# A change to a kernel

A Trainium2 kernel in raw Bass. Each change is traced through the code before it is run; then its result is given, and at the end why.

## The inputs

The reference program's inputs, by name, type and shape:

~~~text
x: float32 [32, 128, 256]
ctx_1024: float32 [32, 128, 256]
g_xattn: float32 [1]
g_ffn: float32 [1]
L0_xattn_Wi: float32 [256, 256]
L0_xattn_bi: float32 [256]
L0_xattn_Wg: float32 [256, 256]
L0_xattn_bg: float32 [256]
L0_xattn_A: float32 [256, 256]
L0_xattn_Bm: float32 [256, 256]
L0_xattn_Wo: float32 [256, 256]
L0_xattn_bo: float32 [256]
L0_xattn_decay: float32 [1, 16, 1]
L0_ffn_W1: float32 [1024, 256]
L0_ffn_b1: float32 [1024]
L0_ffn_W2: float32 [256, 1024]
L0_ffn_b2: float32 [256]
~~~

## The kernel

This version passes the check below. Parts that the changes do not touch are left out, as marked.

~~~python
import concourse.bass as bass
from concourse import mybir
from contextlib import ExitStack
def build(nc, x_in, ctx_in, wsq_in, w1_in, w2_in, cols_in, rows_in, out):
    f32 = mybir.dt.float32
    f32r = mybir.dt.float32r
    f16 = mybir.dt.float16
    bf16 = mybir.dt.bfloat16
    i32 = mybir.dt.int32
    ALU = mybir.AluOpType
    ACT = mybir.ActivationFunctionType
    AX = mybir.AxisListType
    P = 128
    NC, _, TILES, D = x_in.shape
    K = D // P
    B = ctx_in.shape[3]
    T = ctx_in.shape[4]
    N = B * T
    F = w1_in.shape[2] // P
    PAIRS = F // 2
    LN_EPS, Q_EPS = 1e-5, 1e-5
    STATE_SCALE = 2.0 ** 4
    OUT_SCALE = 2.0 ** 12
    NORM_SCALE = 2.0 ** 10
    WEIGHT_TOP = 2.0 ** 8
    HIDDEN_TOP = 2.0 ** 13
    HIDDEN_BOUND = float(D)
    assert K == 2 and T * B * K <= 512 and TILES * P == N and F % 2 == 0 and NC % 2 == 0
    C_BI, C_BG, C_DECAY, C_B1 = 0, K, 2 * K, 3 * K
    C_GX, C_GF = 3 * K + F, 3 * K + F + 1
    NCOLS = 3 * K + F + 2
    WI, WG, BM, WA, WO = range(5)
    ctx = ExitStack()
    with ctx:
        def sb(name, shape, dt=f32):
            return ctx.enter_context(nc.sbuf_tensor(name, shape, dt))
        def sem(name):
            return ctx.enter_context(nc.semaphore(name))
# ... lines 39 to 46 left out
        w1_raw, w2_raw = sb("w1_raw", [P, K, F * P]), sb("w2_raw", [P, F, D])
        w1_q, w2_q = sb("w1_q", [P, K, F * P], bf16), sb("w2_q", [P, F, D], bf16)
        below = sb("below", [P, 2 * F * D])
        w_abs, unused = sb("w_abs", [P, 4, F * D // 2]), sb("unused", [P, 1])
        cols = sb("cols", [P, NCOLS])
        rows = sb("rows", [P, 2, D])
        bo_g, b2_g = sb("bo_g", [P, D]), sb("b2_g", [P, D])
        b1_s = sb("b1_s", [P, F])
        ident = sb("ident", [P, P])
        ones = sb("ones", [P, P])
        idle = sb("idle", [P, D], bf16)
        minus_half, eps = sb("minus_half", [P, TILES]), sb("eps", [P, TILES])
        mx = sb("mx", [P, 3])
        mx_t = sb("mx_t", [3, 1])
        mx_d = sb("mx_d", [3, 3])
        top = sb("top", [P, 3])
        pow2 = sb("pow2", [P, 3])
        inv = sb("inv", [P, 3])
        sc = sb("sc", [P, 8])
        S_A, S_CH, I_CH, S_WO, S_W1, S_H = (sc[:, n:n + 1] for n in range(6))
        gates = sb("gates", [P, 2])
        gate_sc = sb("gate_sc", [P, 2])
        gsum = sb("gsum", [P, 4])
        gpart = sb("gpart", [P, 2])
        thr = sb("thr", [P, 2])
        thr_n = sb("thr_n", [P, 2])
        x_norm = sb("x_norm", [P, 2, TILES, D])
        x_res = sb("x_res", [P, 2, TILES, D])
# ... lines 75 to 86 left out
        rest_hi, rest_lo = sb("rest_hi", [P, K, N], f32r), sb("rest_lo", [P, K, N], f32r)
        gate = sb("gate", [P, 2, K, N])
        state = sb("state", [P, 2, K, N])
        m_hi, m_lo = sb("m_hi", [P, K, B], f16), sb("m_lo", [P, K, B], f16)
        m_all = sb("m_all", [P, K, B])
        s_hi, s_lo = sb("s_hi", [P, K, N], f16), sb("s_lo", [P, K, N], f16)
        x_bo = sb("x_bo", [P, TILES, D])
        x1 = sb("x1", [P, TILES, D])
        x1_b2 = sb("x1_b2", [P, 2, TILES, D])
        st2, mv2 = sb("st2", [P, TILES, 6]), sb("mv2", [P, TILES, 2])
        ve2, rs2 = sb("ve2", [P, TILES]), sb("rs2", [P, TILES])
        xh2 = sb("xh2", [P, TILES, D])
        xt_hi = sb("xt_hi", [P, 2, K, N], f16)
        xt_lo = sb("xt_lo", [P, 2, K, N], f16)
        hid = sb("hid", [P, 2, 2, N])
        h_hi, h_lo = sb("h_hi", [P, F, N], f16), sb("h_lo", [P, F, N], f16)
        y = sb("y", [P, 2, TILES, D])
        def bank(name):
            return ctx.enter_context(nc.psum_tensor(name, [P, 512], f32))
# ... lines 106 to 108 left out
        y_ps, att_ps = bank("y_ps"), bank("att_ps")
        cols_in_s, rows_in_s = sem("cols_in_s"), sem("rows_in_s")
# ... lines 111 to 113 left out
        x_res_in = [sem("x_res_in0"), sem("x_res_in1")]
# ... lines 115 to 118 left out
        dve_prep = sem("dve_prep")
        act_prep = sem("act_prep")
        pool_prep = sem("pool_prep")
# ... lines 122 to 126 left out
        inp_sum, inp_set, inp_hi_set, inp_lo_set = sem("inp_sum"), sem("inp_set"), sem("inp_hi_set"), sem("inp_lo_set")
        gate_sum, gate_set = sem("gate_sum"), sem("gate_set")
        rest_set, rest_hi_set, rest_lo_set = sem("rest_set"), sem("rest_hi_set"), sem("rest_lo_set")
        m_hi_set, m_all_set, m_lo_set = sem("m_hi_set"), sem("m_all_set"), sem("m_lo_set")
        step_sum, state_set = sem("step_sum"), sem("state_set")
        s_hi_set, s_lo_set = sem("s_hi_set"), sem("s_lo_set")
        att_sum, x_bo_set, x1_set, x1_b2_set = sem("att_sum"), sem("x_bo_set"), sem("x1_set"), sem("x1_b2_set")
        stats2, mean2, vare2, rstd2, xh2_set = (sem(n) for n in ("stats2", "mean2", "vare2", "rstd2", "xh2_set"))
        xh2_t, xt_hi_set, xt_lo_set = sem("xh2_t"), sem("xt_hi_set"), sem("xt_lo_set")
        hid_sum, hid_set, h_hi_set, h_lo_set = sem("hid_sum"), sem("hid_set"), sem("h_hi_set"), sem("h_lo_set")
        y_sum, y_set = sem("y_sum"), sem("y_set")
        def number(q):
            return 2 * q[0] + q[1] if isinstance(q[0], int) else q[0] * 2 + q[1]
        def plus(q, d):
            return (q[0], q[1] + d)
        def upto(q, per=1, k=None):
            return number(q) * per + (per if k is None else k)
        def landed(q):
            return q[0] * 16 + (q[1] // 2 + 1) * 16
        def exists(q):
            return not isinstance(q[0], int) or 0 <= q[1] < NC
        HEAD, TAIL = 4, 4
        BODIES = NC + 2
        TURNS = (BODIES - HEAD - TAIL) // 2
        def run(eng, body):
            for n in range(HEAD):
                body((0, n))
            with eng.Fori(0, TURNS) as i:
                for u in range(2):
                    body((i, HEAD + u))
            for n in range(BODIES - TAIL, BODIES):
                body((0, n))
        def stages(c):
            if not isinstance(c[0], int):
                return plus(c, 2), plus(c, 1), c, plus(c, -1), plus(c, -2)
            return tuple(plus(c, d) if exists(plus(c, d)) else None for d in (2, 1, 0, -1, -2))
        TERNARY_AT = {(0, 5): (0,), (0, 6): (1,), (0, 7): (2,), (1, 0): (3,), (1, 1): (4,), (1, 3): (5,),
                      (1, 5): (6,), (1, 7): (7,)}
        HIDDEN_SLOTS = (0, 1, 2, 4)
        def quarter(w, n):
            size = F * D // QUARTERS
            return w[:, :, :].rearrange("p k n -> p (k n)")[:, n * size:(n + 1) * size]
        def below_of(n):
            size = F * D // QUARTERS
            return below[:, n * size:(n + 1) * size]
        def step_cols(j):
            return slice(j * B, (j + 1) * B)
        QUARTERS = 4
        PREP = ["zero", "keep", "mx", "mx_t", "mx_d", "bound", "top", "inv", "s_a", "sc", "a_lo", "bm_lo", "aw_lo", "gates_out",
                "gpart", "gmean", "thr", "thr_n"]
        PREP += [f"sign{n}" for n in range(2 * QUARTERS)]
        done = {name: n + 1 for n, name in enumerate(PREP)}
        PPREP = ["wi", "wg", "wo_scaled", "wo"] + [f"below{n}" for n in range(2 * QUARTERS)]
        pdone = {name: n + 1 for n, name in enumerate(PPREP)}
        APREP = ["gates", "wi", "wg", "a", "bm", "aw", "sums", "wo"]
# ... lines 182 to 185 left out
        def _(sp):
            def load_norm(q):
                if exists(plus(q, -2)):
                    sp.wait_ge(xh1_set, upto(plus(q, -2)))
                    sp.wait_ge(squared, upto(plus(q, -2)))
                sp.dma_start(x_norm[:, q[1] % 2, :, :], x_in[number(q)]).then_inc(x_norm_in[q[1] % 2], 16)
                sp.dma_start(cx[:, q[1] % 2, :, :, :], ctx_in[number(q)]).then_inc(cx_in[q[1] % 2], 16)
            load_norm((0, 0))
            for n in (WA, WG, BM):
                sp.dma_start(wsq[n][:, :, :], wsq_in[n]).then_inc(wsq_in_s[n], 16)
            load_norm((0, 1))
            sp.dma_start(rows[:, :, :], rows_in).then_inc(rows_in_s, 16)
            sp.dma_start(w1_raw[:, :, :], w1_in).then_inc(w1_in_s, 16)
            sp.dma_start(w2_raw[:, :, :], w2_in).then_inc(w2_in_s, 16)
            def store(q):
                sp.wait_ge(y_set, upto(q))
                sp.dma_start(out[number(q)], y[:, q[1] % 2, :, :]).then_inc(stored[q[1] % 2], 16)
            def body(c):
                norm, project, chain, attend, ffn = stages(c)
                if norm:
                    load_norm(norm)
                if chain:
                    if exists(plus(chain, -2)):
                        sp.wait_ge(x_bo_set, upto(plus(chain, -2)))
                    sp.dma_start(x_res[:, c[1] % 2, :, :], x_in[number(chain)]).then_inc(x_res_in[c[1] % 2], 16)
                if exists(plus(c, -3)):
                    store(plus(c, -3))
            run(sp, body)
            store((0, NC - 1))
            for par in range(2):
                sp.wait_ge(stored[par], NC // 2 * 16)
        @block.gpsimd
        def _(pool):
            nc.gpsimd.memset(idle[:, :], 0.0).then_inc(idle_set, 1)
            nc.gpsimd.memset(ident[:, :], 0.0).then_inc(const_set, 1)
            nc.gpsimd.memset(ones[:, :], 1.0).then_inc(const_set, 1)
            nc.gpsimd.memset(minus_half[:, :], -0.5)
            nc.gpsimd.memset(eps[:, :], LN_EPS).then_inc(const_set, 1)
            nc.gpsimd.memset(state[:, 1, :, N - B:N], 0.0).then_inc(const_set, 1)
            pool.wait_ge(const_set, 4)
            nc.gpsimd.affine_select(out=ident[:, :], in_=ident[:, :], compare_op=ALU.not_equal, fill=1.0,
                                    base=0, pattern=[[-1, P]], channel_multiplier=1).then_inc(const_set, 1)
            def rstd1_of(q):
                pool.wait_ge(mean1, upto(q))
                nc.gpsimd.tensor_tensor(ve1[:, :], mv1[:, :, 1], eps[:, :], ALU.add).then_inc(vare1, 1)
                pool.wait_ge(vare1, upto(q))
                if exists(plus(q, -1)):
                    pool.wait_ge(xh1_set, upto(plus(q, -1)))
                nc.gpsimd.tensor_tensor(rs1[:, :], ve1[:, :], minus_half[:, :], ALU.pow).then_inc(rstd1, 1)
            def low(name, whole, high, part):
                pool.wait_ge(act_prep, adone[name])
                high = high[:, :, :] if high.dtype == f16 else high[:, :, :].bitcast(f32)
                nc.gpsimd.tensor_tensor(part[:, :, :], whole[:, :, :], high, ALU.subtract).then_inc(pool_prep, 1)
            rstd1_of((0, 0))
            low("wi", wsq[WI], wi_hi, wi_lo)
            low("wg", wsq[WG], wg_hi, wg_lo)
            rstd1_of((0, 1))
            pool.wait_ge(dve_prep, done["sc"])
            nc.gpsimd.tensor_scalar(wo_scaled[:, :, :], wsq[WO][:, :, :], S_WO, None, ALU.mult).then_inc(pool_prep, 1)
            pool.wait_ge(pool_prep, pdone["wo_scaled"])
            def find_below(lo, hi):
                pool.wait_ge(dve_prep, done["thr_n"])
                for n in range(lo, hi):
                    w, piece = n // QUARTERS, n % QUARTERS
                    nc.gpsimd.tensor_scalar(below_of(n), quarter((w1_raw, w2_raw)[w], piece), thr_n[:, w:w + 1],
                                            None, ALU.is_lt).then_inc(pool_prep, 1)
            def body(c):
                norm, project, chain, attend, ffn = stages(c)
                if attend:
                    pool.wait_ge(x_res_in[attend[1] % 2], landed(attend))
                    if isinstance(c[0], int) and c[1] == 1:
                        pool.wait_ge(dve_prep, done["gates_out"])
                    if exists(plus(attend, -1)):
                        pool.wait_ge(x1_set, upto(plus(attend, -1)))
                    nc.gpsimd.tensor_tensor(x_bo[:, :, :], x_res[:, attend[1] % 2, :, :],
                                            bo_g[:, :].unsqueeze(1).to_broadcast([P, TILES, D]), ALU.add).then_inc(x_bo_set, 1)
                if norm:
                    rstd1_of(norm)
                if isinstance(c[0], int) and c[1] == 0:
                    low("wo", wo_scaled, wo_hi, wo_lo)
                    find_below(0, 6)
                if isinstance(c[0], int) and c[1] == 1:
                    find_below(6, 8)
                if attend:
                    pool.wait_ge(mean2, upto(attend))
                    nc.gpsimd.tensor_tensor(ve2[:, :], mv2[:, :, 1], eps[:, :], ALU.add).then_inc(vare2, 1)
                    pool.wait_ge(vare2, upto(attend))
                    nc.gpsimd.tensor_tensor(rs2[:, :], ve2[:, :], minus_half[:, :], ALU.pow).then_inc(rstd2, 1)
                    if exists(plus(attend, -2)):
                        pool.wait_ge(y_set, upto(plus(attend, -2)))
                    nc.gpsimd.tensor_tensor(x1_b2[:, attend[1] % 2, :, :], x1[:, :, :],
                                            b2_g[:, :].unsqueeze(1).to_broadcast([P, TILES, D]), ALU.add).then_inc(x1_b2_set, 1)
            run(pool, body)
        @block.scalar
        def _(act):
            act.dma_start(wsq[WI][:, :, :], wsq_in[WI]).then_inc(wsq_in_s[WI], 16)
            act.dma_start(cols[:, :], cols_in).then_inc(cols_in_s, 16)
            act.dma_start(wsq[WO][:, :, :], wsq_in[WO]).then_inc(wsq_in_s[WO], 16)
            act.wait_ge(const_set, 4)
            nc.scalar.activation(unused[:, :], ones[:, 0:1], ACT.Sigmoid)
            act.wait_ge(cols_in_s, 16)
            nc.scalar.activation(gates[:, :], cols[:, C_GX:C_GX + 2], ACT.Tanh).then_inc(act_prep, 1)
            def square(q):
                act.wait_ge(cx_in[q[1] % 2], landed(q))
                if exists(plus(q, -1)):
                    act.wait_ge(r_set, upto(plus(q, -1)))
                nc.scalar.activation(cx2[:, :, :, :], cx[:, q[1] % 2, :, :, :], ACT.Square).then_inc(squared, 1)
            square((0, 0))
            act.wait_ge(wsq_in_s[WI], 16)
            nc.scalar.copy(wi_hi[:, :, :], wsq[WI][:, :, :]).then_inc(act_prep, 1)
            act.wait_ge(wsq_in_s[WG], 16)
            nc.scalar.copy(wg_hi[:, :, :], wsq[WG][:, :, :]).then_inc(act_prep, 1)
            def ret_high(q):
                act.wait_ge(ret_set, upto(q))
                nc.scalar.copy(ret_hi[:, :, :], ret[:, :, :]).then_inc(ret_hi_set, 1)
            def inp_out(q):
                act.wait_ge(inp_sum, upto(q))
                for m in range(K):
                    last = nc.scalar.activation(inp[:, m, :], inp_ps[:, m * N:(m + 1) * N], ACT.Identity,
                                                bias=cols[:, C_BI + m:C_BI + m + 1])
                last.then_inc(inp_set, 1)
                act.wait_ge(inp_set, upto(q))
                nc.scalar.copy(inp_hi[:, :, :], inp[:, :, :]).then_inc(inp_hi_set, 1)
            def gate_out(q):
                act.wait_ge(gate_sum, upto(q))
                for m in range(K):
                    last = nc.scalar.activation(gate[:, q[1] % 2, m, :], ret_ps[:, m * N:(m + 1) * N], ACT.Sigmoid,
                                                bias=cols[:, C_BG + m:C_BG + m + 1])
                last.then_inc(gate_set, 1)
            def rest_high(q):
                act.wait_ge(rest_set, upto(q))
                nc.scalar.copy(rest_hi[:, :, :], rest[:, :, :]).then_inc(rest_hi_set, 1)
            def state_high(q):
                act.wait_ge(state_set, upto(q, T))
                nc.scalar.mul(s_hi[:, :, :], state[:, q[1] % 2, :, :], OUT_SCALE).then_inc(s_hi_set, 1)
            def normed_high(q):
                act.wait_ge(xh2_t, upto(q))
                nc.scalar.mul(xt_hi[:, q[1] % 2, :, :], att_ps[:, :].rearrange("p (k n) -> p k n", k=K), NORM_SCALE).then_inc(xt_hi_set, 1)
            def hidden(q, p):
                act.wait_ge(hid_sum, upto(q, PAIRS, p + 1))
                if p >= 2:
                    act.wait_ge(h_lo_set, upto(q, PAIRS, p - 1))
                elif exists(plus(q, -1)):
                    act.wait_ge(h_lo_set, upto(plus(q, -1), PAIRS, PAIRS + p - 1))
                for u in range(2):
                    last = nc.scalar.activation(hid[:, p % 2, u, :], hid_ps[p % 2][:, u * N:(u + 1) * N], ACT.Relu,
                                                bias=b1_s[:, 2 * p + u:2 * p + u + 1])
                last.then_inc(hid_set, 1)
            def hidden_high(q, p):
                act.wait_ge(hid_set, upto(q, PAIRS, p + 1))
                nc.scalar.copy(h_hi[:, 2 * p:2 * p + 2, :], hid[:, p % 2, :, :]).then_inc(h_hi_set, 1)
            def tanh_step(q, j):
                act.wait_ge(step_sum, upto(q, T, j + 1))
                nc.scalar.activation(state[:, q[1] % 2, :, step_cols(j)],
                                     pre_ps[q[1] % 2][:, :].rearrange("p (k n) -> p k n", k=K)[:, :, step_cols(j)],
                                     ACT.Tanh, scale=I_CH).then_inc(state_set, 1)
            def half_sum(n):
                w = (w1_raw[:, :, :].rearrange("p k n -> p (k n)") if n < 2 else
                     w2_raw[:, :, :].rearrange("p f n -> p (f n)"))
                act.wait_ge(w1_in_s if n < 2 else w2_in_s, 16)
                size = F * D // 2
                return nc.scalar.activation(w_abs[:, n, :], w[:, n % 2 * size:(n % 2 + 1) * size], ACT.Abs,
                                            accum_out=gsum[:, n:n + 1])
            def scaled_high(high, weight, by):
                act.wait_ge(wsq_in_s[weight], 16)
                nc.scalar.mul(high[:, :, :], wsq[weight][:, :, :], by).then_inc(act_prep, 1)
            ret_high((0, 0))
            square((0, 1))
            act.wait_ge(dve_prep, done["s_a"])
            scaled_high(a_hi, WA, S_A)
            inp_out((0, 0))
            act.wait_ge(dve_prep, done["sc"])
            scaled_high(bm_hi, BM, S_CH)
            scaled_high(aw_hi, WA, S_CH)
            gate_out((0, 0))
            rest_high((0, 0))
            half_sum(0)
            half_sum(1)
            def body(c):
                norm, project, chain, attend, ffn = stages(c)
                peeled = c[1] if isinstance(c[0], int) else None
                if attend:
                    state_high(attend)
                for j in range(T):
                    if chain:
                        tanh_step(chain, j)
                    if j == 1 and project:
                        ret_high(project)
                    if j in HIDDEN_SLOTS and ffn:
                        hidden(ffn, HIDDEN_SLOTS.index(j))
                        hidden_high(ffn, HIDDEN_SLOTS.index(j))
                    if j == 3 and project:
                        inp_out(project)
                    if j == 5:
                        if project:
                            gate_out(project)
                        if norm:
                            square(norm)
                    if j == 6:
                        if project:
                            rest_high(project)
                        if attend:
                            normed_high(attend)
                    if peeled == 0:
                        if j == 0:
                            half_sum(2)
                        if j == 1:
                            half_sum(3).then_inc(act_prep, 1)
                        if j == 2:
                            scaled_high(wo_hi, WO, S_WO)
                    for n in TERNARY_AT.get((peeled, j - 1) if j else (None if peeled is None else peeled - 1, T - 1), ()):
                        if n < QUARTERS:
                            act.wait_ge(dve_prep, done[f"sign{n}"])
                            nc.scalar.mul(quarter(w1_q, n), quarter(w1_raw, n), S_W1).then_inc(act_prep, 1)
            run(act, body)
        @block.vector
        def _(dve):
            def prep(name, ins):
                ins.then_inc(dve_prep, 1)
                dve.wait_ge(dve_prep, done[name])
            def norm_stats(q):
                dve.wait_ge(x_norm_in[q[1] % 2], landed(q))
                for t in range(TILES):
                    last = nc.vector.bn_stats(st1[:, t, :], x_norm[:, q[1] % 2, t, :])
                last.then_inc(stats1, 1)
                dve.wait_ge(stats1, upto(q))
            def norm_mean(q):
                for t in range(TILES):
                    last = nc.vector.bn_aggr(mv1[:, t, :], st1[:, t, :])
                last.then_inc(mean1, 1)
            def norm_apply(q):
                dve.wait_ge(rstd1, upto(q))
                if exists(plus(q, -1)):
                    dve.wait_ge(xh1_t, upto(plus(q, -1)))
                for t in range(TILES):
                    last = nc.vector.tensor_scalar(xh1[:, t, :], x_norm[:, q[1] % 2, t, :], mv1[:, t, 0:1],
                                                   rs1[:, t:t + 1], ALU.subtract, ALU.mult)
                last.then_inc(xh1_set, 1)
            def scan(q):
                dve.wait_ge(squared, upto(q))
                if exists(plus(q, -1)):
                    for k in range(K):
                        last = nc.vector.scalar_tensor_tensor(
                            out=cx2[:, k, :, 0], in0=r[:, k, :, T - 1], scalar=cols[:, C_DECAY + k:C_DECAY + k + 1],
                            in1=cx2[:, k, :, 0], op0=ALU.mult, op1=ALU.add)
                    last.then_inc(r_first, 1)
                    dve.wait_ge(r_first, upto(plus(q, -1)))
                nc.vector.tensor_tensor_scan(r[:, :, :, :].rearrange("p k b t -> p (k b t)"),
                                             keep[:, :, :, :].rearrange("p k b t -> p (k b t)"),
                                             cx2[:, :, :, :].rearrange("p k b t -> p (k b t)"),
                                             0.0, ALU.mult, ALU.add).then_inc(r_set, 1)
            def retain(q):
                dve.wait_ge(xh1_t, upto(q))
                dve.wait_ge(r_set, upto(q))
                nc.vector.tensor_tensor(ret[:, :, :].rearrange("p k (t b) -> p k t b", t=T),
                                        ret_ps[:, :].rearrange("p (k t b) -> p k t b", k=K, t=T),
                                        r[:, :, :, :].rearrange("p k b t -> p k t b"), ALU.mult).then_inc(ret_set, 1)
            def ret_low(q):
                dve.wait_ge(ret_hi_set, upto(q))
                nc.vector.tensor_tensor(ret_lo[:, :, :], ret[:, :, :], ret_hi[:, :, :].bitcast(f32),
                                        ALU.subtract).then_inc(ret_lo_set, 1)
            def inp_low(q):
                dve.wait_ge(inp_hi_set, upto(q))
                nc.vector.tensor_tensor(inp_lo[:, :, :], inp[:, :, :], inp_hi[:, :, :].bitcast(f32),
                                        ALU.subtract).then_inc(inp_lo_set, 1)
            def rest_all(q):
                dve.wait_ge(gate_set, upto(q))
                nc.vector.scalar_tensor_tensor(out=rest[:, :, :], in0=gate[:, q[1] % 2, :, :], scalar=1.0,
                                               in1=inp[:, :, :], op0=ALU.subtract, op1=ALU.mult,
                                               reverse0=True).then_inc(rest_set, 1)
            def rest_low(q):
                dve.wait_ge(rest_hi_set, upto(q))
                nc.vector.tensor_tensor(rest_lo[:, :, :], rest[:, :, :], rest_hi[:, :, :].bitcast(f32),
                                        ALU.subtract).then_inc(rest_lo_set, 1)
            def gated_state(q, j):
                par = q[1] % 2
# ... lines 462 to 472 left out
                nc.vector.scalar_tensor_tensor(out=m_hi[:, :, :], in0=before, scalar=STATE_SCALE, in1=now,
                                               op0=ALU.mult, op1=ALU.mult).then_inc(m_hi_set, 1)
                nc.vector.scalar_tensor_tensor(out=m_all[:, :, :], in0=before, scalar=STATE_SCALE, in1=now,
                                               op0=ALU.mult, op1=ALU.mult).then_inc(m_all_set, 1)
                dve.wait_ge(m_all_set, upto(q, T, j + 1))
                nc.vector.tensor_tensor(m_lo[:, :, :], m_all[:, :, :], m_hi[:, :, :], ALU.subtract).then_inc(m_lo_set, 1)
            def state_low(q):
                dve.wait_ge(s_hi_set, upto(q))
                nc.vector.scalar_tensor_tensor(out=s_lo[:, :, :], in0=state[:, q[1] % 2, :, :], scalar=OUT_SCALE,
                                               in1=s_hi[:, :, :], op0=ALU.mult, op1=ALU.subtract).then_inc(s_lo_set, 1)
            def residual(q):
                dve.wait_ge(x_bo_set, upto(q))
                if exists(plus(q, -1)):
                    dve.wait_ge(x1_b2_set, upto(plus(q, -1)))
                dve.wait_ge(att_sum, upto(q))
                nc.vector.scalar_tensor_tensor(out=x1[:, :, :], in0=att_ps[:, :].rearrange("p (t d) -> p t d", t=TILES),
                                               scalar=gate_sc[:, 0:1], in1=x_bo[:, :, :],
                                               op0=ALU.mult, op1=ALU.add).then_inc(x1_set, 1)
            def x1_stats(q):
                dve.wait_ge(x1_set, upto(q))
                for t in range(TILES):
                    last = nc.vector.bn_stats(st2[:, t, :], x1[:, t, :])
                last.then_inc(stats2, 1)
                dve.wait_ge(stats2, upto(q))
            def x1_mean(q):
                for t in range(TILES):
                    last = nc.vector.bn_aggr(mv2[:, t, :], st2[:, t, :])
                last.then_inc(mean2, 1)
            def x1_apply(q):
                dve.wait_ge(rstd2, upto(q))
                for t in range(TILES):
                    last = nc.vector.tensor_scalar(xh2[:, t, :], x1[:, t, :], mv2[:, t, 0:1], rs2[:, t:t + 1],
                                                   ALU.subtract, ALU.mult)
                last.then_inc(xh2_set, 1)
            def normed_low(q):
                dve.wait_ge(xt_hi_set, upto(q))
                nc.vector.scalar_tensor_tensor(out=xt_lo[:, q[1] % 2, :, :], in0=att_ps[:, :].rearrange("p (k n) -> p k n", k=K),
                                               scalar=NORM_SCALE, in1=xt_hi[:, q[1] % 2, :, :],
                                               op0=ALU.mult, op1=ALU.subtract).then_inc(xt_lo_set, 1)
            def hidden_low(q, p):
                dve.wait_ge(h_hi_set, upto(q, PAIRS, p + 1))
                nc.vector.tensor_tensor(h_lo[:, 2 * p:2 * p + 2, :], hid[:, p % 2, :, :],
                                        h_hi[:, 2 * p:2 * p + 2, :], ALU.subtract).then_inc(h_lo_set, 1)
            def finish(q):
                dve.wait_ge(x1_b2_set, upto(q))
                if exists(plus(q, -2)):
                    dve.wait_ge(stored[q[1] % 2], landed(plus(q, -2)))
                dve.wait_ge(y_sum, upto(q))
                nc.vector.scalar_tensor_tensor(out=y[:, q[1] % 2, :, :], in0=y_ps[:, :].rearrange("p (t d) -> p t d", t=TILES),
                                               scalar=gate_sc[:, 1:2], in1=x1_b2[:, q[1] % 2, :, :],
                                               op0=ALU.mult, op1=ALU.add).then_inc(y_set, 1)
            def scaled_low(name, high, part, weight, by):
                dve.wait_ge(act_prep, adone[name])
                high = high[:, :, :] if high.dtype == f16 else high[:, :, :].bitcast(f32)
                prep(f"{name}_lo", nc.vector.scalar_tensor_tensor(out=part[:, :, :], in0=wsq[weight][:, :, :],
                                                                  scalar=by, in1=high, op0=ALU.mult,
                                                                  op1=ALU.subtract))
# ... lines 530 to 560 left out
            prep("sc", nc.vector.tensor_scalar(S_H, inv[:, 2:3], HIDDEN_TOP, None, ALU.mult))
# ... lines 562 to 565 left out
            scaled_low("bm", bm_hi, bm_lo, BM, S_CH)
            scaled_low("aw", aw_hi, aw_lo, WA, S_CH)
            dve.wait_ge(act_prep, adone["gates"])
            nc.vector.tensor_scalar(gate_sc[:, 0:1], pow2[:, 1:2], 1.0 / (WEIGHT_TOP * OUT_SCALE), gates[:, 0:1],
                                    ALU.mult, ALU.mult)
            nc.vector.tensor_scalar(gate_sc[:, 1:2], pow2[:, 2:3], 1.0 / HIDDEN_TOP, gates[:, 1:2], ALU.mult, ALU.mult)
            nc.vector.tensor_scalar(b1_s[:, :], cols[:, C_B1:C_B1 + F], S_H, None, ALU.mult)
            dve.wait_ge(rows_in_s, 16)
            nc.vector.tensor_scalar(b2_g[:, :], rows[:, 1, :], gates[:, 1:2], None, ALU.mult)
            prep("gates_out", nc.vector.tensor_scalar(bo_g[:, :], rows[:, 0, :], gates[:, 0:1], None, ALU.mult))
            norm_apply((0, 1))
            rest_all((0, 0))
            scan((0, 1))
            rest_low((0, 0))
            def sums_of_partition():
                dve.wait_ge(act_prep, adone["sums"])
                prep("gpart", nc.vector.tensor_reduce(gpart[:, :], gsum[:, :].rearrange("p (w h) -> p w h", w=2),
                                                                  AX.X, ALU.add))
            def threshold():
                dve.wait_ge(pe_prep, 3)
                prep("gmean", nc.vector.tensor_scalar(thr[:, :], y_ps[:, 0:2], 1.0 / (F * P * D), Q_EPS,
                                                      ALU.mult, ALU.add))
                prep("thr", nc.vector.tensor_scalar(thr[:, :], thr[:, :], 0.5, None, ALU.mult))
                prep("thr_n", nc.vector.tensor_scalar(thr_n[:, :], thr[:, :], -1.0, None, ALU.mult))
            def ternary(n):
                w, piece = n // QUARTERS, n % QUARTERS
                raw = quarter((w1_raw, w2_raw)[w], piece)
                dve.wait_ge(pool_prep, pdone[f"below{n}"])
                prep(f"sign{n}", nc.vector.scalar_tensor_tensor(out=quarter((w1_raw, w2_q)[w], piece), in0=raw,
                                                                scalar=thr[:, w:w + 1], in1=below_of(n),
                                                                op0=ALU.is_gt, op1=ALU.subtract))
# ... lines 597 to 659 left out
        def _(pe):
# ... lines 661 to 670 left out
            def normed_t(q):
                pe.wait_ge(xh1_set, upto(q))
                for t in range(TILES):
                    for k in range(K):
                        last = nc.tensor.transpose(ret_ps[:, k * N + t * P:k * N + (t + 1) * P],
                                                   xh1[:, t, k * P:(k + 1) * P], ident[:, :])
                last.then_inc(xh1_t, 1)
            def inp_product(q):
                pe.wait_ge(ret_lo_set, upto(q))
                parts(lambda m: inp_ps[:, m * N:(m + 1) * N], wi_hi, wi_lo, ret_hi, ret_lo).then_inc(inp_sum, 1)
            def gate_product(q):
                pe.wait_ge(inp_lo_set, upto(q))
                parts(lambda m: ret_ps[:, m * N:(m + 1) * N], wg_hi, wg_lo, inp_hi, inp_lo).then_inc(gate_sum, 1)
            def from_inp(q, m):
                if m == 0 and exists(plus(q, -2)):
                    pe.wait_ge(state_set, upto(plus(q, -2), T))
                parts(lambda m: pre_ps[q[1] % 2][:, m * N:(m + 1) * N], bm_hi, bm_lo, inp_hi, inp_lo,
                      start=True, stop=False, blocks=(m,))
            def from_rest(q):
                pe.wait_ge(rest_lo_set, upto(q))
                parts(lambda m: pre_ps[q[1] % 2][:, m * N:(m + 1) * N], aw_hi, aw_lo, rest_hi, rest_lo,
                      start=False, stop=False)
            def step(q, j):
                pe.wait_ge(m_hi_set, upto(q, T, j + 1))
                for m in range(K):
                    for k in range(K):
                        for w in (a_hi, a_lo):
                            nc.tensor.matmul(pre_ps[q[1] % 2][:, m * N + j * B:m * N + (j + 1) * B],
                                             w[:, k, m * P:(m + 1) * P], m_hi[:, k, :],
                                             start=False, stop=False, skip_group_check=True)
                pe.wait_ge(m_lo_set, upto(q, T, j + 1))
                for m in range(K):
                    for k in range(K):
# ... lines 704 to 706 left out
                last.then_inc(step_sum, 1)
            def output_product(q, t):
                if t == 0:
                    pe.wait_ge(s_lo_set, upto(q))
                cut = slice(t * P, (t + 1) * P)
                terms = [(s, w, k) for k in range(K) for s, w in ((s_hi, wo_hi), (s_hi, wo_lo), (s_lo, wo_hi))]
                for n, (s, w, k) in enumerate(terms):
                    last = nc.tensor.matmul(att_ps[:, t * D:(t + 1) * D], s[:, k, cut], w[:, k, :],
                                            start=n == 0, stop=n == len(terms) - 1)
                if t == TILES - 1:
                    last.then_inc(att_sum, 1)
            def x1_t(q):
                pe.wait_ge(xh2_set, upto(q))
                for t in range(TILES):
                    for k in range(K):
                        last = nc.tensor.transpose(att_ps[:, k * N + t * P:k * N + (t + 1) * P],
                                                   xh2[:, t, k * P:(k + 1) * P], ident[:, :])
                last.then_inc(xh2_t, 1)
            def hidden_product(q, p):
                if p == 0:
                    pe.wait_ge(xt_lo_set, upto(q))
                if p >= 2:
                    pe.wait_ge(hid_set, upto(q, PAIRS, p - 1))
                elif exists(plus(q, -1)):
                    pe.wait_ge(hid_set, upto(plus(q, -1), PAIRS, PAIRS + p - 1))
                par = q[1] % 2
                for u in range(2):
# ... lines 734 to 736 left out
                        last = nc.tensor.matmul(hid_ps[p % 2][:, u * N:(u + 1) * N], w1_q[:, k, cut], v[:, par, k, :],
                                                start=n == 0, stop=n == len(terms) - 1)
                last.then_inc(hid_sum, 1)
            def y_product(q, f):
                if f == 0 and exists(plus(q, -1)):
                    pe.wait_ge(y_set, upto(plus(q, -1)))
                pe.wait_ge(h_lo_set, upto(q, PAIRS, f // 2 + 1))
                for t in range(TILES):
                    for h in (h_hi, h_lo):
                        last = nc.tensor.matmul(y_ps[:, t * D:(t + 1) * D], h[:, f, t * P:(t + 1) * P], w2_q[:, f, :],
                                                start=f == 0 and t == 0 and h is h_hi,
                                                stop=f == F - 1 and h is h_lo, skip_group_check=True)
                if f == F - 1:
                    last.then_inc(y_sum, 1)
            def keep_warm(n):
                for _ in range(n):
                    nc.tensor.matmul(hid_ps[1][:, 0:D], idle[:, 0:P], idle[:, :], start=True, stop=True)
            WARM = {"start": 38, "mx": 6, "top": 4, "inp": 16, "bm": 8}
            WARM_STEP = (6, 4)
            pe.wait_ge(idle_set, 1)
            keep_warm(WARM["start"])
            pe.wait_ge(const_set, 5)
            normed_t((0, 0))
            pe.wait_ge(dve_prep, done["mx"])
            nc.tensor.transpose(att_ps[0:3, 0:P], mx[:, :], ident[:, :]).then_inc(pe_prep, 1)
            keep_warm(WARM["mx"])
            pe.wait_ge(dve_prep, done["mx_d"])
            nc.tensor.matmul(y_ps[:, 0:3], ones[0:3, :], mx_d[:, :], start=True, stop=True).then_inc(pe_prep, 1)
            keep_warm(WARM["top"])
            pe.wait_ge(pool_prep, pdone["wi"])
            inp_product((0, 0))
            keep_warm(WARM["inp"])
            pe.wait_ge(pool_prep, pdone["wg"])
            gate_product((0, 0))
            pe.wait_ge(dve_prep, done["bm_lo"])
            from_inp((0, 0), 0)
            from_inp((0, 0), 1)
            keep_warm(WARM["bm"])
            pe.wait_ge(dve_prep, done["aw_lo"])
            from_rest((0, 0))
            def body(c):
                norm, project, chain, attend, ffn = stages(c)
                peeled = c[1] if isinstance(c[0], int) else None
                for j in range(T):
                    if chain:
                        step(chain, j)
                    if ffn and j < PAIRS:
                        if peeled == 2 and j == 0:
                            pe.wait_ge(act_prep, adone[f"w1_q{QUARTERS - 1}"])
                        hidden_product(ffn, j)
                    if j == 0 and project:
                        normed_t(project)
                    if j < TILES and attend:
                        if peeled == 1 and j == 0:
                            pe.wait_ge(pool_prep, pdone["wo"])
                        output_product(attend, j)
                    if j == 2 and project:
                        inp_product(project)
                    if j == 4 and project:
                        gate_product(project)
                    if ffn:
                        if peeled == 2 and j == 3:
                            pe.wait_ge(dve_prep, done[f"sign{2 * QUARTERS - 1}"])
                        for f in {3: (0, 1), 4: (2,), 5: (3, 4, 5), 6: (6, 7)}.get(j, ()):
                            y_product(ffn, f)
                    if j == 5 and attend:
                        x1_t(attend)
                    if project:
                        if j == 6:
                            from_inp(project, 0)
                        if j == 7:
                            from_inp(project, 1)
                            from_rest(project)
                    if peeled == 0 and j == 2:
                        pe.wait_ge(dve_prep, done["gpart"])
                        nc.tensor.matmul(y_ps[:, 0:2], ones[:, :], gpart[:, :], start=True,
                                         stop=True).then_inc(pe_prep, 1)
                    if peeled in (0, 1):
                        keep_warm(WARM_STEP[peeled])
            run(pe, body)
def kernel(x, ctx_1024, g_xattn, g_ffn, L0_xattn_Wi, L0_xattn_bi, L0_xattn_Wg, L0_xattn_bg, L0_xattn_A,
# ... lines 818 to 821 left out
    P, T = 128, 8
    x, ctx = np.asarray(x), np.asarray(ctx_1024)
    B, S, D = x.shape
    NC, K, TILES = S // T, D // P, T * B // P
    STEPS = T // TILES
    def lhs_t(w):
        t = np.asarray(w).T
        return np.ascontiguousarray(t.reshape(t.shape[0] // P, P, t.shape[1]).transpose(1, 0, 2))
    def column(v):
        return np.asarray(v).reshape(-1, P).T
    decay = np.repeat(np.asarray(L0_xattn_decay).reshape(-1), D // L0_xattn_decay.shape[1])
    gates = np.broadcast_to(np.concatenate([np.asarray(g_xattn), np.asarray(g_ffn)])[None, :], (P, 2))
# ... lines 834 to 845 left out
    args = [nc.dram_tensor(n, a.shape, mybir.dt.from_np(a.dtype), kind="ExternalInput").ap() for n, a in arrays.items()]
    args.append(nc.dram_tensor("y_out", (NC, P, TILES, D), mybir.dt.float32, kind="ExternalOutput").ap())
# ... lines 848 to 851 left out
~~~

## The check

Each version is built for the chip and then run in the instruction-level simulator with its race detector on. The run must end, and the outputs must be finite and agree with the reference within bounds. A version can fail by a data race, a semaphore race, a deadlock, NaN or inf, wrong values, a read of memory that it has not written, or a refusal by the build. The simulator fills memory that was never written with NaN and refuses most reads of bytes that still belong to an earlier tile.

## Change 1, to the kernel above

~~~diff
--- before.py
+++ after.py
@@ -50,7 +50,10 @@
         w_abs, unused = sb("w_abs", [P, 4, F * D // 2]), sb("unused", [P, 1])
         cols = sb("cols", [P, NCOLS])
         rows = sb("rows", [P, 2, D])
-        bo_g, b2_g = sb("bo_g", [P, D]), sb("b2_g", [P, D])
+        bias, bias_rest = sb("bias", [P, 2, D]), sb("bias_rest", [P, 2, D])
+        bias_hi, bias_mid = sb("bias_hi", [P, 2, D], bf16), sb("bias_mid", [P, 2, D], bf16)
+        bias_rows = sb("bias_rows", [P, 2, D], bf16)
+        ones_b = sb("ones_b", [P, P], bf16)
         b1_s = sb("b1_s", [P, F])
         ident = sb("ident", [P, P])
         ones = sb("ones", [P, P])
@@ -63,7 +66,7 @@
         pow2 = sb("pow2", [P, 3])
         inv = sb("inv", [P, 3])
         sc = sb("sc", [P, 8])
-        S_A, S_CH, I_CH, S_WO, S_W1, S_H = (sc[:, n:n + 1] for n in range(6))
+        S_A, S_CH, I_CH, S_WO, S_W1, S_H, S_BO = (sc[:, n:n + 1] for n in range(7))
         gates = sb("gates", [P, 2])
         gate_sc = sb("gate_sc", [P, 2])
         gsum = sb("gsum", [P, 4])
@@ -90,9 +93,7 @@
         m_hi, m_lo = sb("m_hi", [P, K, B], f16), sb("m_lo", [P, K, B], f16)
         m_all = sb("m_all", [P, K, B])
         s_hi, s_lo = sb("s_hi", [P, K, N], f16), sb("s_lo", [P, K, N], f16)
-        x_bo = sb("x_bo", [P, TILES, D])
-        x1 = sb("x1", [P, TILES, D])
-        x1_b2 = sb("x1_b2", [P, 2, TILES, D])
+        x1 = sb("x1", [P, 2, TILES, D])
         st2, mv2 = sb("st2", [P, TILES, 6]), sb("mv2", [P, TILES, 2])
         ve2, rs2 = sb("ve2", [P, TILES]), sb("rs2", [P, TILES])
         xh2 = sb("xh2", [P, TILES, D])
@@ -130,7 +131,8 @@
         m_hi_set, m_all_set, m_lo_set = sem("m_hi_set"), sem("m_all_set"), sem("m_lo_set")
         step_sum, state_set = sem("step_sum"), sem("state_set")
         s_hi_set, s_lo_set = sem("s_hi_set"), sem("s_lo_set")
-        att_sum, x_bo_set, x1_set, x1_b2_set = sem("att_sum"), sem("x_bo_set"), sem("x1_set"), sem("x1_b2_set")
+        att_sum, x1_set = sem("att_sum"), sem("x1_set")
+        bias_prep = sem("bias_prep")
         stats2, mean2, vare2, rstd2, xh2_set = (sem(n) for n in ("stats2", "mean2", "vare2", "rstd2", "xh2_set"))
         xh2_t, xt_hi_set, xt_lo_set = sem("xh2_t"), sem("xt_hi_set"), sem("xt_lo_set")
         hid_sum, hid_set, h_hi_set, h_lo_set = sem("hid_sum"), sem("hid_set"), sem("h_hi_set"), sem("h_lo_set")
@@ -206,7 +208,7 @@
                     load_norm(norm)
                 if chain:
                     if exists(plus(chain, -2)):
-                        sp.wait_ge(x_bo_set, upto(plus(chain, -2)))
+                        sp.wait_ge(x1_set, upto(plus(chain, -2)))
                     sp.dma_start(x_res[:, c[1] % 2, :, :], x_in[number(chain)]).then_inc(x_res_in[c[1] % 2], 16)
                 if exists(plus(c, -3)):
                     store(plus(c, -3))
@@ -222,6 +224,8 @@
             nc.gpsimd.memset(minus_half[:, :], -0.5)
             nc.gpsimd.memset(eps[:, :], LN_EPS).then_inc(const_set, 1)
             nc.gpsimd.memset(state[:, 1, :, N - B:N], 0.0).then_inc(const_set, 1)
+            nc.gpsimd.memset(ones_b[:, :], 1.0)
+            nc.gpsimd.memset(bias_rows[:, :, :], 0.0).then_inc(bias_prep, 1)
             pool.wait_ge(const_set, 4)
             nc.gpsimd.affine_select(out=ident[:, :], in_=ident[:, :], compare_op=ALU.not_equal, fill=1.0,
                                     base=0, pattern=[[-1, P]], channel_multiplier=1).then_inc(const_set, 1)
@@ -249,18 +253,22 @@
                     w, piece = n // QUARTERS, n % QUARTERS
                     nc.gpsimd.tensor_scalar(below_of(n), quarter((w1_raw, w2_raw)[w], piece), thr_n[:, w:w + 1],
                                             None, ALU.is_lt).then_inc(pool_prep, 1)
+            def bias_pieces():
+                pool.wait_ge(bias_prep, 3)
+                nc.gpsimd.tensor_tensor(bias_rest[:, :, :], bias[:, :, :], bias_hi[:, :, :], ALU.subtract)
+                nc.gpsimd.tensor_tensor(bias_mid[:, :, :], bias[:, :, :], bias_hi[:, :, :], ALU.subtract).then_inc(bias_prep, 1)
+                pool.wait_ge(bias_prep, 4)
+                nc.gpsimd.tensor_copy(bias_rows[32:33, :, :], bias_mid[32:33, :, :]).then_inc(bias_prep, 1)
+                pool.wait_ge(bias_prep, 5)
+                nc.gpsimd.tensor_tensor(bias_rows[64:65, :, :], bias_rest[64:65, :, :], bias_mid[64:65, :, :],
+                                        ALU.subtract).then_inc(bias_prep, 1)
+                pool.wait_ge(bias_prep, 6)
             def body(c):
                 norm, project, chain, attend, ffn = stages(c)
-                if attend:
-                    pool.wait_ge(x_res_in[attend[1] % 2], landed(attend))
-                    if isinstance(c[0], int) and c[1] == 1:
-                        pool.wait_ge(dve_prep, done["gates_out"])
-                    if exists(plus(attend, -1)):
-                        pool.wait_ge(x1_set, upto(plus(attend, -1)))
-                    nc.gpsimd.tensor_tensor(x_bo[:, :, :], x_res[:, attend[1] % 2, :, :],
-                                            bo_g[:, :].unsqueeze(1).to_broadcast([P, TILES, D]), ALU.add).then_inc(x_bo_set, 1)
                 if norm:
                     rstd1_of(norm)
+                if isinstance(c[0], int) and c[1] == 0:
+                    bias_pieces()
                 if isinstance(c[0], int) and c[1] == 0:
                     low("wo", wo_scaled, wo_hi, wo_lo)
                     find_below(0, 6)
@@ -271,10 +279,6 @@
                     nc.gpsimd.tensor_tensor(ve2[:, :], mv2[:, :, 1], eps[:, :], ALU.add).then_inc(vare2, 1)
                     pool.wait_ge(vare2, upto(attend))
                     nc.gpsimd.tensor_tensor(rs2[:, :], ve2[:, :], minus_half[:, :], ALU.pow).then_inc(rstd2, 1)
-                    if exists(plus(attend, -2)):
-                        pool.wait_ge(y_set, upto(plus(attend, -2)))
-                    nc.gpsimd.tensor_tensor(x1_b2[:, attend[1] % 2, :, :], x1[:, :, :],
-                                            b2_g[:, :].unsqueeze(1).to_broadcast([P, TILES, D]), ALU.add).then_inc(x1_b2_set, 1)
             run(pool, body)
         @block.scalar
         def _(act):
@@ -359,6 +363,13 @@
             scaled_high(aw_hi, WA, S_CH)
             gate_out((0, 0))
             rest_high((0, 0))
+            act.wait_ge(rows_in_s, 16)
+            act.wait_ge(dve_prep, done["gates_out"])
+            nc.scalar.mul(bias[:, 0, :], rows[:, 0, :], S_BO)
+            nc.scalar.mul(bias[:, 1, :], rows[:, 1, :], S_H).then_inc(bias_prep, 1)
+            act.wait_ge(bias_prep, 2)
+            nc.scalar.copy(bias_rows[0:1, :, :], bias[0:1, :, :])
+            nc.scalar.copy(bias_hi[:, :, :], bias[:, :, :]).then_inc(bias_prep, 1)
             half_sum(0)
             half_sum(1)
             def body(c):
@@ -481,17 +492,16 @@
                 nc.vector.scalar_tensor_tensor(out=s_lo[:, :, :], in0=state[:, q[1] % 2, :, :], scalar=OUT_SCALE,
                                                in1=s_hi[:, :, :], op0=ALU.mult, op1=ALU.subtract).then_inc(s_lo_set, 1)
             def residual(q):
-                dve.wait_ge(x_bo_set, upto(q))
-                if exists(plus(q, -1)):
-                    dve.wait_ge(x1_b2_set, upto(plus(q, -1)))
+                par = q[1] % 2
+                dve.wait_ge(x_res_in[par], landed(q))
                 dve.wait_ge(att_sum, upto(q))
-                nc.vector.scalar_tensor_tensor(out=x1[:, :, :], in0=att_ps[:, :].rearrange("p (t d) -> p t d", t=TILES),
-                                               scalar=gate_sc[:, 0:1], in1=x_bo[:, :, :],
+                nc.vector.scalar_tensor_tensor(out=x1[:, par, :, :], in0=att_ps[:, :].rearrange("p (t d) -> p t d", t=TILES),
+                                               scalar=gate_sc[:, 0:1], in1=x_res[:, par, :, :],
                                                op0=ALU.mult, op1=ALU.add).then_inc(x1_set, 1)
             def x1_stats(q):
                 dve.wait_ge(x1_set, upto(q))
                 for t in range(TILES):
-                    last = nc.vector.bn_stats(st2[:, t, :], x1[:, t, :])
+                    last = nc.vector.bn_stats(st2[:, t, :], x1[:, q[1] % 2, t, :])
                 last.then_inc(stats2, 1)
                 dve.wait_ge(stats2, upto(q))
             def x1_mean(q):
@@ -501,7 +511,7 @@
             def x1_apply(q):
                 dve.wait_ge(rstd2, upto(q))
                 for t in range(TILES):
-                    last = nc.vector.tensor_scalar(xh2[:, t, :], x1[:, t, :], mv2[:, t, 0:1], rs2[:, t:t + 1],
+                    last = nc.vector.tensor_scalar(xh2[:, t, :], x1[:, q[1] % 2, t, :], mv2[:, t, 0:1], rs2[:, t:t + 1],
                                                    ALU.subtract, ALU.mult)
                 last.then_inc(xh2_set, 1)
             def normed_low(q):
@@ -514,12 +524,11 @@
                 nc.vector.tensor_tensor(h_lo[:, 2 * p:2 * p + 2, :], hid[:, p % 2, :, :],
                                         h_hi[:, 2 * p:2 * p + 2, :], ALU.subtract).then_inc(h_lo_set, 1)
             def finish(q):
-                dve.wait_ge(x1_b2_set, upto(q))
                 if exists(plus(q, -2)):
                     dve.wait_ge(stored[q[1] % 2], landed(plus(q, -2)))
                 dve.wait_ge(y_sum, upto(q))
                 nc.vector.scalar_tensor_tensor(out=y[:, q[1] % 2, :, :], in0=y_ps[:, :].rearrange("p (t d) -> p t d", t=TILES),
-                                               scalar=gate_sc[:, 1:2], in1=x1_b2[:, q[1] % 2, :, :],
+                                               scalar=gate_sc[:, 1:2], in1=x1[:, q[1] % 2, :, :],
                                                op0=ALU.mult, op1=ALU.add).then_inc(y_set, 1)
             def scaled_low(name, high, part, weight, by):
                 dve.wait_ge(act_prep, adone[name])
@@ -569,10 +578,8 @@
             nc.vector.tensor_scalar(gate_sc[:, 0:1], pow2[:, 1:2], 1.0 / (WEIGHT_TOP * OUT_SCALE), gates[:, 0:1],
                                     ALU.mult, ALU.mult)
             nc.vector.tensor_scalar(gate_sc[:, 1:2], pow2[:, 2:3], 1.0 / HIDDEN_TOP, gates[:, 1:2], ALU.mult, ALU.mult)
-            nc.vector.tensor_scalar(b1_s[:, :], cols[:, C_B1:C_B1 + F], S_H, None, ALU.mult)
-            dve.wait_ge(rows_in_s, 16)
-            nc.vector.tensor_scalar(b2_g[:, :], rows[:, 1, :], gates[:, 1:2], None, ALU.mult)
-            prep("gates_out", nc.vector.tensor_scalar(bo_g[:, :], rows[:, 0, :], gates[:, 0:1], None, ALU.mult))
+            nc.vector.tensor_scalar(S_BO, inv[:, 1:2], WEIGHT_TOP * OUT_SCALE, None, ALU.mult)
+            prep("gates_out", nc.vector.tensor_scalar(b1_s[:, :], cols[:, C_B1:C_B1 + F], S_H, None, ALU.mult))
             norm_apply((0, 1))
             rest_all((0, 0))
             scan((0, 1))
@@ -710,9 +717,10 @@
                     pe.wait_ge(s_lo_set, upto(q))
                 cut = slice(t * P, (t + 1) * P)
                 terms = [(s, w, k) for k in range(K) for s, w in ((s_hi, wo_hi), (s_hi, wo_lo), (s_lo, wo_hi))]
+                nc.tensor.matmul(att_ps[:, t * D:(t + 1) * D], ones_b[:, :], bias_rows[:, 0, :], start=True, stop=False)
                 for n, (s, w, k) in enumerate(terms):
                     last = nc.tensor.matmul(att_ps[:, t * D:(t + 1) * D], s[:, k, cut], w[:, k, :],
-                                            start=n == 0, stop=n == len(terms) - 1)
+                                            start=False, stop=n == len(terms) - 1)
                 if t == TILES - 1:
                     last.then_inc(att_sum, 1)
             def x1_t(q):
@@ -740,11 +748,15 @@
             def y_product(q, f):
                 if f == 0 and exists(plus(q, -1)):
                     pe.wait_ge(y_set, upto(plus(q, -1)))
+                if f == 0:
+                    for t in range(TILES):
+                        nc.tensor.matmul(y_ps[:, t * D:(t + 1) * D], ones_b[:, :], bias_rows[:, 1, :],
+                                         start=t == 0, stop=False, skip_group_check=True)
                 pe.wait_ge(h_lo_set, upto(q, PAIRS, f // 2 + 1))
                 for t in range(TILES):
                     for h in (h_hi, h_lo):
                         last = nc.tensor.matmul(y_ps[:, t * D:(t + 1) * D], h[:, f, t * P:(t + 1) * P], w2_q[:, f, :],
-                                                start=f == 0 and t == 0 and h is h_hi,
+                                                start=False,
                                                 stop=f == F - 1 and h is h_lo, skip_group_check=True)
                 if f == F - 1:
                     last.then_inc(y_sum, 1)
@@ -789,6 +801,7 @@
                     if j < TILES and attend:
                         if peeled == 1 and j == 0:
                             pe.wait_ge(pool_prep, pdone["wo"])
+                            pe.wait_ge(bias_prep, 6)
                         output_product(attend, j)
                     if j == 2 and project:
                         inp_product(project)
~~~

### Trace

1. The hunks in order.
   - `bo_g`, `b2_g` go. `bias`, `bias_rest` (f32), `bias_hi`, `bias_mid`, `bias_rows` and `ones_b` (bf16) come.
   - `S_BO` names column 6 of `sc`.
   - `x_bo`, `x1_b2` go; `x1` gets a parity dimension.
   - Semaphores `x_bo_set`, `x1_b2_set` go; `bias_prep` comes.
   - SP: the `x_res` reload waits on `x1_set`.
   - Pool: two memsets and `bias_pieces` are added; the `x_bo` and `x1_b2` adds go.
   - ACT: two `mul` and two `copy` before `half_sum(0)`.
   - DVE: `residual` reads `x_res`; stats, apply and finish read `x1[:, par]`; the `gates_out` block changes.
   - PE: one bias matmul per `t` in `output_product`, two in `y_product` at `f == 0`, and a wait for `bias_prep` 6.

2. Space. D = 256, TILES = 2. Added: 2048 + 2048 + 3·1024 + 256 = 7424 bytes. `x1` grows by 2048; `x_bo` (2048), `x1_b2` (4096), `bo_g` and `b2_g` (2048) leave. Net growth is 1280 bytes per partition, small. `sc` is `[P, 8]`, so column 6 exists.

3. Can `bias_prep` be met by the wrong increments? They are: Pool memset of `bias_rows`, ACT second `mul`, ACT copy to `bias_hi`, Pool `bias_mid`, Pool copy to row 32, Pool subtract to row 64. ACT waits for 2 before issuing the copy that gives the third, and Pool waits for 3 before the fourth. Value 2 therefore needs both the memset and the `mul`. The two are also ordered: ACT first waits for `gates_out`, which lies behind `mx_d` and the PE transpose that needs `const_set` 5, and Pool's `affine_select` for that count follows the memset. Waits 4, 5 and 6 follow a single Pool chain. No alternate set of increments fits.

4. Who writes each new byte before its read?
   - `bias`: two ACT `mul`, the second carrying the increment, and ACT waits for 2 before reading it. The Trainium skill describes the ScalarE queue as strict FIFO, and a wait stands between producer and reader.
   - `bias_rows`: zeroed on all 128 partitions. Row 0 is written by ACT after wait 2, row 32 by Pool after wait 4, row 64 after wait 5.
   - `bias_rest`: its instruction carries no increment, but the next Pool instruction covers the same partitions and carries the fourth. Each Q7 core keeps its own order over its 16 partitions, and completion of the next instruction needs all eight cores. Partition 64 is read by its own core after that wait.
   - `ones_b`: memset just before the incrementing `bias_rows` memset, over the same partitions. PE sees it after `bias_prep` 6.
   These chains leave no unwritten row in the 128-row contraction.

5. Is PE's wait early enough? Body 1 has attend = chunk 0; at `j == 0` PE waits for `bias_prep` 6 before `output_product`. The first `y_product` is body 2, `j == 3`. Both reads of `bias_rows` follow.

6. Deadlock in the prologue? ACT waits for `rows_in_s` (an SP load with no dependence on ACT's later work) and `gates_out`. Before `gates_out`, DVE needs `bm_hi`, `aw_hi` and `gates` from ACT, all issued earlier by ACT. `rest_high((0, 0))` already needs DVE's `rest_all`, which stands after `gates_out`. Pool in body 0 does `rstd1_of` for chunk 2, then waits for `bias_prep` 3, which ACT gives before its body 0. `low("wo")` needs ACT's `wo_hi` at body 0, `j == 2`, after those copies. PE's wait in body 1 needs only Pool body 0. DVE body lines are left out, but no new wait from DVE to Pool was added. No cycle closes.

7. Scaling. `S_BO = inv[:, 1:2] * WEIGHT_TOP * OUT_SCALE`; the residual multiplies by `gate_sc[:, 0:1] = pow2[:, 1:2] / (WEIGHT_TOP * OUT_SCALE) * gate`. With `inv` the reciprocal of `pow2` (defining lines left out), the result is gate·bo, as `bo_g` was. For y, `S_H = inv[:, 2:3] * HIDDEN_TOP` against `pow2[:, 2:3] / HIDDEN_TOP`: again gate·b2. Rows 0, 32 and 64 hold hi, mid and (rest − mid); ones in every weight cell sum the three pieces, about 24 bits. `bias_rows[:, 0, :]` is bo and `[:, 1, :]` is b2, matching `rows`.

8. PSUM bits in `att_ps`, one bank of 512 f32. t = 0: the bias matmul has start=True, clears the bank's bits and writes columns 0–255; the six terms add. t = 1: start=True clears the bits again and writes 256–511; columns 0–255 keep their data and get no more adds. The Trainium skill's PSUM page says the clear touches bits, not data. The bias matmul stands after the `s_lo_set` wait, in the place of the former first term.

9. PSUM bits in `y_ps`. t = 0 has start=True, t = 1 start=False onto cleared bits, so it overwrites and sets them. All later terms have start=False and add. The matmuls sit before the `h_lo_set` wait: could DVE still read the bank? For q ≥ 1 `y_set(q − 1)` is waited first. For q = 0 the threshold reads of `y_ps` come before the `sign7` step, and PE waits for `sign7` in body 2 at `j == 3` before `y_product`. The bank is free.

10. `x_res`. The reload for chunk c waits for `x1_set` of c − 2, signalled by the instruction that now reads the slot. DVE itself waits `x_res_in[par]` for `landed(q)`: chunk 0 gives 16, chunk 2 gives 32, loop chunk (i, 5) gives 16i + 48. SP in body c needs `residual(c − 2)` from DVE's body c − 1, whose load was issued in body c − 2, so the pipeline advances. The next increment on a parity follows `x1_set`, hence follows the wait.

11. `x1` with two slots. `residual(q)` runs in body q + 1, `finish(q)` in body q + 2, `residual(q + 2)` in body q + 3, all on DVE. Chunk 0: written body 1, last read body 2, overwritten body 3. The last chunk, NC − 1, is finished in body NC + 1, the final one. Read-after-write has the `x1_set` wait in `x1_stats`, well ahead of `finish`. Pool no longer reads `x1`, so the removed waits guarded nothing that remains there.

12. Other duties of the removed Pool waits. `rs2(q)` overwrites what `x1_apply(q − 1)` reads: Pool waits `mean2(q)`, produced by DVE after that apply. `mv2` is rewritten only after DVE's `rstd2(q − 1)` wait. Pool's old `gates_out` wait covered `bo_g` alone. `b1_s` still has `cols` landed through `adone["gates"]`, and ACT now waits `gates_out` directly. `rows` is read only by ACT, behind `rows_in_s`, in the printed lines.

13. Legality. Pool operands are all SBUF, with starts at 0, 32 and 64. The matmul is bf16 `[128,128]` by `[128,256]` into f32, within one bank. DVE's residual takes one PSUM tensor and one SBUF tensor. The S_BO write is column 6 of `sc`, bytes no other engine reads before `gates_out`.

14. Weighing. No fault was followed to a failure. The riskiest new access is PE's read of `bias_rows`, written by two engines; `pe.wait_ge(bias_prep, 6)` closes it. Remaining doubt lies in the left-out DVE body order and scale definitions. The forecast is a pass.

Verdict before the run: it passes the check (chance of passing: 89 in 100).

### Result

The version passed the check. It also gave the right result on a Trainium2 chip.

## Why change 1 passed

A near version failed with a data race:

~~~text
RaceCondition: Serialization hazard (Pool instruction with Q7 core 0 reading SBUF partitions 32-47 then Pool instruction with Q7 core 2 reading SBUF partitions 32-47): the earlier instruction is Pool instruction #26 and engine Pool is only synchronized with Pool instructions through #25 when the current instruction issues; two Q7 cores both reading, or both writing, the same 16 SBUF partitions at the same time can corrupt data and hang the Pool engine (seen on trn2 hardware). Make the Pool engine wait for the earlier instruction's completion before it issues the current one.
Earlier instruction:
[cut]
~~~

From that version to this one:

~~~diff
--- before.py
+++ after.py
@@ -259,7 +259,9 @@
                 nc.gpsimd.tensor_tensor(bias_mid[:, :, :], bias[:, :, :], bias_hi[:, :, :], ALU.subtract).then_inc(bias_prep, 1)
                 pool.wait_ge(bias_prep, 4)
-                nc.gpsimd.tensor_copy(bias_rows[32:33, :, :], bias_mid[32:33, :, :])
+                nc.gpsimd.tensor_copy(bias_rows[32:33, :, :], bias_mid[32:33, :, :]).then_inc(bias_prep, 1)
+                pool.wait_ge(bias_prep, 5)
                 nc.gpsimd.tensor_tensor(bias_rows[64:65, :, :], bias_rest[64:65, :, :], bias_mid[64:65, :, :],
                                         ALU.subtract).then_inc(bias_prep, 1)
+                pool.wait_ge(bias_prep, 6)
             def body(c):
                 norm, project, chain, attend, ffn = stages(c)
@@ -800,5 +802,5 @@
                         if peeled == 1 and j == 0:
                             pe.wait_ge(pool_prep, pdone["wo"])
-                            pe.wait_ge(bias_prep, 5)
+                            pe.wait_ge(bias_prep, 6)
                         output_product(attend, j)
                     if j == 2 and project:
~~~

The most fragile place is `bias_pieces`, where three partition maps meet on Pool. The cores of a Pool instruction are counted from its operand's start partition. In the copy of `bias_mid[32:33, :, :]`, core 0 therefore serves partitions 32-47. In an instruction starting at 0, core 2 does.

The near version had no increment on that copy and no wait after the copy or the subtract. Its message says the earlier instruction has core 0 reading 32-47, which fits the copy, while the later one has core 2 reading them. The subtract starts at 64, so it does not fit. The later one is likely the next instruction starting at 0, the `low("wo", ...)` subtract; the message is cut and does not name it.

The new increment on the copy with `pool.wait_ge(bias_prep, 5)` completes the copy before anything follows. `pool.wait_ge(bias_prep, 6)` does the same for the subtract, whose core 0 reads 64-79, partitions that core 4 serves from start 0. Before the copy, `pool.wait_ge(bias_prep, 4)` already covers the two full-height subtractions.

The rule on simultaneous reads comes from the message. The Trainium skill's GPSIMD page adds that consecutive Pool instructions are not a barrier between cores, and warns of stale reads. Dropping only one of the two waits was not run.

The trace in hindsight. The forecast was right, but the place that nearly broke was not seen. Step 3 listed the waits for 4, 5 and 6 only as increment counting; no step asked whether two cores could read the same partitions.

Step 4 is false at "Partition 64 is read by its own core after that wait": core 4 wrote it from start 0, and core 0 of the subtract starting at 64 reads it. The wait for 4 makes that safe. Step 12 is false at "covered `bo_g` alone": the removed lines have DVE write `b2_g` just before the `bo_g` instruction that carries `gates_out`, so Pool's wait covered `b2_g` too. This is harmless, since Pool's reads of both are gone. Step 14 named PE's read of `bias_rows` as riskiest; the near run points to Pool's reads in `bias_pieces`.

Steps 6, 7, 11 and 12 rested partly on left-out DVE order or the definition of `inv`. The simulator pass and the right chip result support those assumptions for this run. The 1280 bytes of growth recount correctly.

To carry over. When a change adds Pool compute instructions with start partitions other than 0, map the cores from each operand's start and check for a completion wait between neighbours whose different cores touch the same 16 partitions, reads against reads included, up to the next full-height instruction.
